# A change to a kernel

A Trainium2 kernel in raw Bass for eight cores. Each change is traced through the code before it is run; then its result is given, and at the end why.

## The inputs

The reference program's inputs, by name, type and shape, before any split over the cores:

~~~text
dense_ctx: float32 [1024, 16]
ids: int32 [1024, 32]
tbl_0: float32 [12500, 64]
tbl_1: float32 [125000, 64]
tbl_2: float32 [1250, 64]
tbl_3: float32 [125000, 64]
tbl_4: float32 [125000, 64]
tbl_5: float32 [1000, 64]
tbl_6: float32 [1250, 64]
tbl_7: float32 [1000, 64]
tbl_8: float32 [1250, 64]
tbl_9: float32 [1250, 64]
tbl_10: float32 [12500, 64]
tbl_11: float32 [1000, 64]
tbl_12: float32 [1000, 64]
tbl_13: float32 [1000, 64]
tbl_14: float32 [12500, 64]
tbl_15: float32 [1250, 64]
tbl_16: float32 [12500, 64]
tbl_17: float32 [1250, 64]
tbl_18: float32 [1250, 64]
tbl_19: float32 [1250, 64]
tbl_20: float32 [1250, 64]
tbl_21: float32 [12500, 64]
tbl_22: float32 [12500, 64]
tbl_23: float32 [1000, 64]
tbl_24: float32 [1000, 64]
tbl_25: float32 [12500, 64]
tbl_26: float32 [1000, 64]
tbl_27: float32 [1000, 64]
tbl_28: float32 [1000, 64]
tbl_29: float32 [1250, 64]
tbl_30: float32 [1250, 64]
tbl_31: float32 [1000, 64]
W_top1: float32 [208, 512]
b_top1: float32 [512]
W_top2: float32 [512, 256]
b_top2: float32 [256]
W_top3: float32 [256, 1]
L0_rec_w0: float32 [128, 1024]
L0_rec_b0: float32 [128]
L0_rec_w1: float32 [128, 2048]
L0_rec_b1: float32 [128]
~~~

## The kernel

This version passes the check below. Parts that the changes do not touch are left out, as marked.

~~~python
from contextlib import ExitStack
import numpy as np
import concourse.bass as bass
from concourse import mybir
F32 = mybir.dt.float32
F32R = mybir.dt.float32r
I32 = mybir.dt.int32
ALU = mybir.AluOpType
ACT = mybir.ActivationFunctionType
AXIS = mybir.AxisListType
CORES = 8
P = 128
FIELDS = 32
DIM = 64
HID = 64
DIRECT = 64
OUT = HID + DIRECT
N = 512
SPT = N // DIM
HALF = FIELDS // 2
GATHERS = FIELDS * SPT // P
X_ROWS = 2 * FIELDS
GROUPS = P // FIELDS
RIGHTS = FIELDS // GROUPS
UNIT = RIGHTS // 2
LEFTS = HID // FIELDS
PLAIN = (0, 0)
SPLIT = ((0, UNIT), (1, 0), (1, UNIT))
NSPLIT = len(SPLIT)
PLAINS = UNIT // 2
MIXED = UNIT - PLAINS
FIRST = 1
OTHERS = slice(0, NSPLIT, 2)
LEFT0_STEP = 4
X_SLOTS = 3
OTHER_SLOTS = 2
STACK_SLOTS = 2
PAIR_TILES = 2
ALONE = 2 * PAIR_TILES
ALONE_EARLY = 2
SETS = ((2, 3, 4), (5, 6, 7))
SET_AT = (2, 8)
PAIR_ROWS = HALF * PAIR_TILES
STACK = 3 * PAIR_ROWS
EARLY_GATHERS = 12
EARLY_WRITES = 8
KIND_ALONE = UNIT
KIND_STACK = UNIT + 1
FIRST_KINDS = UNIT + 1
KINDS = FIRST_KINDS + PAIR_TILES
def build(nc, ids, table, spreads, w0_pairs, w0_stacks, w1_blocks, W_top1, W_top2, columns, dense, out):
    S = dense.shape[1]
    DENSE = dense.shape[0]
    TILES = S // SPT
    H1, H2 = W_top1.shape[1], W_top2.shape[1]
    M1, M2 = H1 // P, H2 // P
    LOW = DIRECT + DENSE
    assert FIELDS * 2 == HID == DIM and HALF * SPT == P and TILES % PAIR_TILES == 0
    assert M1 == 2 * LEFTS and M2 == 2 and LOW <= P and TILES > EARLY_GATHERS > EARLY_WRITES
    x_dram = nc.dram_tensor("x_rows", (TILES, X_ROWS, N), F32, kind="Internal").ap()
    with ExitStack() as ctx:
        def sb(name, shape, dt=F32):
            return ctx.enter_context(nc.sbuf_tensor(name, shape, dt))
        def ps(name, shape):
            return ctx.enter_context(nc.psum_tensor(name, shape, F32))
        def sem(name):
            return ctx.enter_context(nc.semaphore(name))
        id_base = sb("id_base", [P, GATHERS * TILES + GATHERS], I32)
        table_rows = sb("table_rows", [P, GATHERS * TILES], I32)
        rows = sb("rows", [P, TILES, GATHERS, DIM])
        xrot = sb("xrot", [P, X_SLOTS, RIGHTS, N])
        xoth = sb("xoth", [P, OTHER_SLOTS, N])
        x32 = sb("x32", [FIELDS, N])
        turns = sb("turns", [FIELDS, 1 + UNIT, P])
        xlow = sb("xlow", [P, N])
        xhigh = sb("xhigh", [P, N])
        z0 = sb("z0", [P, UNIT, N])
        za = sb("za", [P, 2, N])
        zq = sb("zq", [P, N])
        zqh = sb("zqh", [P, N], F32R)
        zql = sb("zql", [P, N], F32R)
        zps = sb("zps", [P, STACK_SLOTS, N], F32R)
# ... lines 83 to 90 left out
        w0 = sb("w0", [P, KINDS, OUT])
# ... lines 92 to 97 left out
        cols = sb("cols", [P, columns.shape[1]])
# ... lines 99 to 105 left out
        flat_rows = rows[:, :, :, :].rearrange("p t g d -> p (t g d)")
        wA = flat_rows[:, 0:2 * H1].rearrange("p (k n) -> p k n", k=2)
        wB = flat_rows[:, 2 * H1:2 * H1 + M1 * H2].rearrange("p (m n) -> p m n", m=M1)
        bias0 = cols[:, 0:1]
        bias1 = cols[:, 1:2]
        biasA = cols[:, 2:2 + M1]
        biasB = cols[:, 2 + M1:2 + M1 + M2]
        wC = cols[:, 2 + M1 + M2:2 + M1 + 2 * M2]
        y0 = ps("y0", [P, N])
        other = ps("other", [P, N])
        y1 = ps("y1", [P, 2, N])
        topA = ps("topA", [P, LEFTS + MIXED, N])
        left = topA[:, 0:LEFTS, :]
        spread = [y1[:, 0, :], y1[:, 1, :]] + [topA[:, LEFTS + m, :] for m in range(2)]
        zm = topA[:, LEFTS:LEFTS + MIXED, :]
        ids_in = sem("ids_in")
        rows_known = sem("rows_known")
        gathered = [sem(f"gathered{t}") for t in range(TILES)]
        x_written = [sem(f"x_written{t}") for t in range(TILES)]
        w0_in = sem("w0_in")
        cols_in = sem("cols_in")
# ... lines 127 to 134 left out
        w1_high = sem("w1_high")
        w1_low = sem("w1_low")
        spreads_in = sem("spreads_in")
        x32_in = sem("x32_in")
        x_spread = sem("x_spread")
        x_copied = sem("x_copied")
        x_first_in = [sem(f"x_first_in{s}") for s in range(X_SLOTS)]
        x_second_in = [sem(f"x_second_in{s}") for s in range(X_SLOTS)]
        other_in = [sem(f"other_in{s}") for s in range(OTHER_SLOTS)]
        other_ready = sem("other_ready")
        alone_in = [sem(f"alone_in{t}") for t in range(ALONE)]
        alone_made = sem("alone_made")
        alone_late_made = sem("alone_late_made")
# ... lines 148 to 153 left out
        z0_made = sem("z0_made")
# ... lines 155 to 158 left out
        l0_done = sem("l0_done")
# ... lines 160 to 166 left out
        w1m_low = sem("w1m_low")
# ... lines 168 to 180 left out
        X_LOADS = GROUPS * 16
        OTHER_LOADS = GROUPS * 16
        STACK_LOADS = 3 * 16
        LEFT_PARTS = (2, 4)
        LOWER, UPPER = range(GROUPS // 2), range(GROUPS // 2, GROUPS)
        LAST = TILES - 1
        block = ctx.enter_context(nc.Block())
        def at_least(eng, s, value):
            if value > 0:
                eng.wait_ge(s, value)
        def view(ap, offset, dims):
            return bass.AP(ap.tensor, ap.offset + offset, [list(ap.ap[0])] + [list(d) for d in dims])
        def x_rows(t, row, dims):
            return bass.AP(x_dram.tensor, x_dram.offset + (t * X_ROWS + row) * N, [list(d) for d in dims])
        def set_pairs_before(k):
            return sum(len(s) for s in SETS[:k])
        def first_loads(t):
            return (t // X_SLOTS + (1 if t % X_SLOTS else 0)) * X_LOADS
        def second_loads(t):
            return (t // X_SLOTS + 1) * X_LOADS
        def load_x(eng, t, halves, groups=range(GROUPS)):
            s = t % X_SLOTS
            for h in halves:
                for g in groups:
                    src = x_rows(t, RIGHTS * g + UNIT * h, [[N, FIELDS], [1, UNIT * N]])
                    eng.dma_start(
                        xrot[FIELDS * g:FIELDS * (g + 1), s, UNIT * h:UNIT * (h + 1), :].rearrange("p j n -> p (j n)"),
                        src).then_inc((x_second_in if h else x_first_in)[s], 16)
        def load_x32(eng, g):
            mine = slice(HALF * g, HALF * (g + 1))
            eng.dma_start(x32[mine, :].rearrange("f (s d) -> f s d", d=DIM), rows[:, 0, g, :]).then_inc(x32_in, 16)
        def other_loads(t):
            return (t // OTHER_SLOTS + t % OTHER_SLOTS) * OTHER_LOADS
        def load_alone(eng, t):
            g = FIELDS * t
            for part, row in ((xlow, 0), (xhigh, HALF)):
                eng.dma_start(part[g:g + FIELDS, :],
                              x_rows(t, row, [[N, FIELDS], [1, N]])).then_inc(alone_in[t], 16)
        def write_x(eng, t, copy):
            dst = x_rows(t, copy * FIELDS, [[DIM, P], [HALF * N, GATHERS], [1, DIM]])
            eng.dma_start(dst, rows[:, t, :, :]).then_inc(x_written[t], 16)
        def load_other(eng, t, groups=range(GROUPS)):
            for g in groups:
                eng.dma_start(xoth[FIELDS * g:FIELDS * (g + 1), t % OTHER_SLOTS, :],
                              x_rows(t, LEFT0_STEP * g, [[N, FIELDS], [1, N]])).then_inc(other_in[t % OTHER_SLOTS], 16)
        @block.gpsimd
        def _(pool):
            pool.wait_ge(ids_in, 16)
            nc.gpsimd.tensor_tensor(
                table_rows[:].rearrange("p (t g) -> p t g", g=GATHERS),
                id_base[:, 0:GATHERS * TILES].rearrange("p (t g) -> p t g", g=GATHERS),
                view(id_base[:], GATHERS * TILES, [[0, TILES], [1, GATHERS]]),
                ALU.add).then_inc(rows_known, 1)
            pool.wait_ge(rows_known, 1)
            def gather(t, g):
                n = GATHERS * t + g
                pool.indirect_dma_start(
                    out=rows[:, t, g, :], out_offset=None, in_=table,
                    in_offset=bass.IndirectOffsetOnAxis(ap=table_rows[:, n:n + 1], axis=0),
                ).then_inc(gathered[t], 16)
            def low1(i, t):
                pool.wait_ge(z_high[i], t + 1)
                at_least(pool, low_done[i], t)
                nc.gpsimd.tensor_tensor(zl[:, i, :, :], z[:, i, :, :], zh[:, i, :, :].bitcast(F32),
                                        ALU.subtract).then_inc(z_low[i], 1)
            def products_alone_late():
                for t in range(ALONE):
                    pool.wait_ge(alone_in[t], 32)
                nc.gpsimd.tensor_tensor(za[:, 1, :], xlow[:], xhigh[:], ALU.mult).then_inc(alone_late_made, 1)
            def products_set(k):
                pool.wait_ge(set_in, 32 * set_pairs_before(k + 1))
                if k:
                    pool.wait_ge(set_high, k)
                    pool.wait_ge(set_low, k)
                mine = slice(0, PAIR_ROWS * len(SETS[k]))
                nc.gpsimd.tensor_tensor(zq[mine, :], xlow[mine, :], xhigh[mine, :], ALU.mult).then_inc(set_made, 1)
            def low_set(k):
                pool.wait_ge(set_high, k + 1)
                if k:
                    for s in range(STACK_SLOTS):
                        used = [n for n in range(SETS[0][0], SETS[k][0]) if n % STACK_SLOTS == s]
                        pool.wait_ge(stack_in[s], len(used) * STACK_LOADS)
                mine = slice(0, PAIR_ROWS * len(SETS[k]))
                nc.gpsimd.tensor_tensor(zql[mine, :], zq[mine, :], zqh[mine, :].bitcast(F32),
                                        ALU.subtract).then_inc(set_low, 1)
            for t in range(EARLY_GATHERS):
                for g in range(GATHERS):
                    gather(t, g)
            pool.wait_ge(alone_made, ALONE_EARLY)
            low1(FIRST, 0)
            gather(EARLY_GATHERS, 0)
            low1(0, 0)
            gather(EARLY_GATHERS, 1)
            products_alone_late()
            low1(2, 0)
            for t in range(1, TILES):
                if t in SET_AT:
                    products_set(SET_AT.index(t))
                low1(0, t)
                if t + EARLY_GATHERS < TILES:
                    gather(t + EARLY_GATHERS, 0)
                if t in SET_AT:
                    low_set(SET_AT.index(t))
                if t < LAST:
                    low1(1, t)
                if t + EARLY_GATHERS < TILES:
                    gather(t + EARLY_GATHERS, 1)
                if t < LAST:
                    low1(2, t)
        @block.sync
        def _(sp):
            sp.dma_start(id_base[:], ids).then_inc(ids_in, 16)
            def load_set(k):
                for m, n in enumerate(SETS[k]):
                    g = PAIR_ROWS * m
                    both = [[N, HALF], [X_ROWS * N, PAIR_TILES], [1, N]]
                    sp.dma_start(xlow[g:g + PAIR_ROWS, :], x_rows(PAIR_TILES * n, 0, both)).then_inc(set_in, 16)
                    sp.dma_start(xhigh[g:g + PAIR_ROWS, :], x_rows(PAIR_TILES * n, HALF, both)).then_inc(set_in, 16)
            def stack_pair(n):
                k = next(k for k, s in enumerate(SETS) if n in s)
                g = PAIR_ROWS * SETS[k].index(n)
                s = n % STACK_SLOTS
                sp.wait_ge(set_high, k + 1)
                sp.wait_ge(set_low, k + 1)
                if n > SETS[0][0] + 1:
                    sp.wait_ge(l0_done, PAIR_TILES * (n - 1))
                for part, source in enumerate((zqh, zqh, zql)):
                    sp.dma_start(zps[PAIR_ROWS * part:PAIR_ROWS * (part + 1), s, :].bitcast(F32),
                                 source[g:g + PAIR_ROWS, :].bitcast(F32)).then_inc(stack_in[s], 16)
            sp.wait_ge(gathered[0], 16 * GATHERS)
            load_x32(sp, 0)
            for copy in range(2):
                write_x(sp, 0, copy)
            sp.wait_ge(gathered[1], 16 * GATHERS)
            for copy in range(2):
                write_x(sp, 1, copy)
            sp.wait_ge(x_written[0], 32)
            load_alone(sp, 0)
            load_x(sp, 0, [1])
            sp.wait_ge(x_written[1], 32)
            load_other(sp, 1)
            load_alone(sp, 1)
            load_x(sp, 1, [0])
            for t in range(2, 4):
                sp.wait_ge(gathered[t], 16 * GATHERS)
                for copy in range(2):
                    write_x(sp, t, copy)
            load_x(sp, 1, [1])
            sp.wait_ge(x_written[2], 32)
            load_other(sp, 2)
            load_alone(sp, 2)
            sp.wait_ge(x_written[3], 32)
            load_alone(sp, 3)
            load_x(sp, 2, range(2))
            for t in range(4, EARLY_WRITES):
                sp.wait_ge(gathered[t], 16 * GATHERS)
                for copy in range(2):
                    write_x(sp, t, copy)
            for t in range(TILES):
                if t + EARLY_WRITES < TILES:
                    sp.wait_ge(gathered[t + EARLY_WRITES], 16 * GATHERS)
                    for copy in range(2):
                        write_x(sp, t + EARLY_WRITES, copy)
                if t + 1 in SET_AT:
                    k = SET_AT.index(t + 1)
                    for m in SETS[k]:
                        for u in range(PAIR_TILES * m, PAIR_TILES * (m + 1)):
                            sp.wait_ge(x_written[u], 32)
                    if k:
                        sp.wait_ge(set_made, k)
                    else:
                        sp.wait_ge(alone_made, ALONE_EARLY)
                        sp.wait_ge(alone_late_made, 1)
                    load_set(k)
                n = t // PAIR_TILES + 1
                if t % PAIR_TILES == 0 and ALONE <= PAIR_TILES * n < TILES:
                    stack_pair(n)
                if t + X_SLOTS < TILES:
                    u = t + X_SLOTS
                    sp.wait_ge(x_written[u], 32)
                    sp.wait_ge(other_ready, u - OTHER_SLOTS + 1)
                    load_other(sp, u)
                    sp.wait_ge(plain_made, t + 1)
# ... lines 364 to 380 left out
        def _(act):
            def place_other(t):
                act.wait_ge(other_in[t % OTHER_SLOTS], other_loads(t))
                act.wait_ge(z0_made, UNIT * t)
                nc.scalar.activation(other[:], xoth[:, t % OTHER_SLOTS, :], ACT.Copy).then_inc(other_ready, 1)
            def hidden_out(t, i):
                act.wait_ge(l0_done, t + 1)
                if i == 0:
                    at_least(act, plain_made, t)
                    at_least(act, mixed_made, t)
                    at_least(act, z_made[0], t)
                else:
                    at_least(act, z_made[1], t)
                    at_least(act, z_made[2], t)
                pieces = ((0, 0, HID), (HID, 0, HID)) if i == 0 else tuple(
                    (FIELDS * g, FIELDS * (1 - g % 2), FIELDS) for g in range(GROUPS))
                for dst, h, n in pieces:
                    nc.scalar.activation(left[dst:dst + n, i, :], y0[DIRECT + h:DIRECT + h + n, :], ACT.Relu,
                                         bias=bias0[DIRECT + h:DIRECT + h + n, :]).then_inc(left_ready[i], 1)
            def direct_out(t):
                act.wait_ge(l0_done, t + 1)
                nc.scalar.activation(y0[0:DIRECT, :], y0[0:DIRECT, :], ACT.Relu,
                                     bias=bias0[0:DIRECT, :]).then_inc(direct_relu, 1)
            def last_out(t):
                act.wait_ge(low_done[NSPLIT - 1], t + 1)
                nc.scalar.activation(y1[:, t % 2, :], y1[:, t % 2, :], ACT.Relu, bias=bias1).then_inc(last_relu, 1)
            def round1(i, t):
                act.wait_ge(z_made[i], t + 1)
                at_least(act, high_done[i], t)
                at_least(act, z_low[i], t)
                nc.scalar.activation(zh[:, i, :, :], z[:, i, :, :], ACT.Copy).then_inc(z_high[i], 1)
            def round_mixed(t):
                act.wait_ge(mixed_made, t + 1)
                at_least(act, mixed_high_done, t)
                at_least(act, mixed_low, t)
                nc.scalar.activation(zmh[:], zm, ACT.Copy).then_inc(mixed_high, 1)
            def round_set(k):
                act.wait_ge(set_made, k + 1)
                if k:
                    for s in range(STACK_SLOTS):
                        used = [n for n in range(SETS[0][0], SETS[k][0]) if n % STACK_SLOTS == s]
                        act.wait_ge(stack_in[s], len(used) * STACK_LOADS)
                rows_of = slice(0, PAIR_ROWS * len(SETS[k]))
                nc.scalar.activation(zqh[rows_of, :], zq[rows_of, :], ACT.Copy).then_inc(set_high, 1)
            act.dma_start(turns[:], spreads).then_inc(spreads_in, 16)
            act.wait_ge(ids_in, 16)
            nc.scalar.activation(hB[:, 0, 0:1], id_base[:, 0:1].bitcast(F32), ACT.Copy)
            act.dma_start(w0_ab, w0_pairs).then_inc(w0_in, 16)
            act.wait_ge(gathered[0], 16 * GATHERS)
            load_x32(act, 1)
            act.dma_start(w1p[:], w1_blocks[:, 0, :, :]).then_inc(w1p_in, 16)
            act.dma_start(cols[:], columns).then_inc(cols_in, 16)
            act.dma_start(w1s[:, FIRST, :, :], w1_blocks[:, 1 + FIRST, :, :]).then_inc(w1_in[0], 16)
            act.dma_start(w0_st, w0_stacks).then_inc(w0_stack_in, 16)
            act.dma_start(w1s[:, OTHERS, :, :], w1_blocks[:, 1 + OTHERS.start:1 + OTHERS.stop:OTHERS.step, :, :]).then_inc(w1_in[1], 16)
            for j in range(UNIT):
                act.wait_ge(x_spread, j + 1)
                nc.scalar.activation(xrot[:, 0, j, :], spread[j], ACT.Copy).then_inc(x_copied, 1)
            act.wait_ge(w1p_in, 16)
            nc.scalar.activation(w1mh[:], w1p[:, PLAINS:UNIT, :], ACT.Copy).then_inc(w1m_high, 1)
            act.wait_ge(w1_in[0], 16)
            nc.scalar.activation(w1h[:, FIRST, :, :], w1s[:, FIRST, :, :], ACT.Copy).then_inc(w1_high, 1)
            act.wait_ge(stack_folded, 1)
            nc.scalar.activation(wp[0:STACK, :, :], w0[0:STACK, KIND_STACK:KINDS, :], ACT.Copy).then_inc(wp_high, 1)
            act.wait_ge(w1_in[1], 16)
            nc.scalar.activation(w1h[:, OTHERS, :, :], w1s[:, OTHERS, :, :], ACT.Copy).then_inc(w1_high, 1)
            act.wait_ge(cols_in, 16)
            hidden_out(0, 0)
            place_other(1)
            direct_out(0)
            hidden_out(0, 1)
            round_mixed(0)
            round1(FIRST, 0)
            round1(0, 0)
# ... lines 455 to 458 left out
            hidden_out(1, 1)
            for t in range(1, TILES):
                round1(0, t)
                if t in SET_AT:
                    round_set(SET_AT.index(t))
                round1(1, t)
                round_mixed(t)
                if t + 2 < TILES:
                    place_other(t + 2)
                round1(2, t)
                if t + 1 < TILES:
                    direct_out(t + 1)
                    hidden_out(t + 1, 0)
                    hidden_out(t + 1, 1)
# ... lines 473 to 482 left out
            act.wait_ge(y_mm, 1)
            nc.scalar.activation(yrow[0:1, :], y1[0:1, 0, 0:S], ACT.Copy).then_inc(y_ready, 1)
        @block.vector
        def _(dve):
            def low_weights(units, n):
                dve.wait_ge(w1_high, n)
                nc.vector.tensor_tensor(w1l[:, units, :, :], w1s[:, units, :, :], w1h[:, units, :, :].bitcast(F32),
                                        ALU.subtract).then_inc(w1_low, 1)
            def low_stack():
                dve.wait_ge(wp_high, 1)
                mine = slice(PAIR_ROWS, 2 * PAIR_ROWS)
                nc.vector.tensor_tensor(wp[mine, :, :], w0[mine, KIND_STACK:KINDS, :], wp[mine, :, :].bitcast(F32),
                                        ALU.subtract).then_inc(wp_low, 1)
            def products_alone(t):
                dve.wait_ge(alone_in[t], 32)
                mine = slice(FIELDS * t, FIELDS * (t + 1))
                nc.vector.tensor_tensor(za[mine, 0, :], xlow[mine, :], xhigh[mine, :], ALU.mult).then_inc(alone_made, 1)
            def products0_start():
                dve.wait_ge(other_ready, 1)
                for j in range(UNIT):
                    dve.wait_ge(x_copied, j + 1)
                    nc.vector.tensor_tensor(z0[:, j, :], other[:], xrot[:, 0, j, :], ALU.mult).then_inc(z0_made, 1)
            def products0(t):
                s = t % X_SLOTS
                dve.wait_ge(x_first_in[s], first_loads(t))
                dve.wait_ge(other_ready, t + 1)
                dve.wait_ge(l0_done, t)
                nc.vector.tensor_tensor(z0[:], view(other[:], 0, [[0, UNIT], [1, N]]), xrot[:, s, 0:UNIT, :],
                                        ALU.mult).then_inc(z0_made, UNIT)
            def operands(unit, t):
                i, first = unit
                s = t % X_SLOTS
                dve.wait_ge(left_ready[i], (t + 1) * LEFT_PARTS[i])
                if first:
                    dve.wait_ge(x_second_in[s], second_loads(t))
                elif t:
                    dve.wait_ge(x_first_in[s], first_loads(t))
                else:
                    dve.wait_ge(x_copied, UNIT)
                return view(left[:, i, :], 0, [[0, UNIT], [1, N]]), xrot[:, s, first:first + UNIT, :]
            def products_plain(t):
                hidden, x = operands(PLAIN, t)
                at_least(dve, plain_done, t)
                nc.vector.tensor_tensor(zp[:], hidden[:, 0:PLAINS, :], x[:, 0:PLAINS, :], ALU.mult).then_inc(plain_made, 1)
            def products_mixed(t):
                hidden, x = operands(PLAIN, t)
                at_least(dve, mixed_low, t)
                nc.vector.tensor_tensor(zm, hidden[:, PLAINS:UNIT, :], x[:, PLAINS:UNIT, :],
                                        ALU.mult).then_inc(mixed_made, 1)
            def low_mixed(t):
                dve.wait_ge(mixed_high, t + 1)
                at_least(dve, mixed_low_done, t)
                nc.vector.tensor_tensor(zml[:], zm, zmh[:].bitcast(F32), ALU.subtract).then_inc(mixed_low, 1)
            def products1(i, t):
                hidden, x = operands(SPLIT[i], t)
                at_least(dve, z_low[i], t)
                nc.vector.tensor_tensor(z[:, i, :, :], hidden, x, ALU.mult).then_inc(z_made[i], 1)
            def low1(i, t):
                dve.wait_ge(z_high[i], t + 1)
                at_least(dve, low_done[i], t)
                nc.vector.tensor_tensor(zl[:, i, :, :], z[:, i, :, :], zh[:, i, :, :].bitcast(F32),
                                        ALU.subtract).then_inc(z_low[i], 1)
            def sum_direct(t):
                dve.wait_ge(direct_relu, t + 1)
                nc.vector.reduce_sum(sum_low[0:DIRECT, t * SPT:(t + 1) * SPT],
                                     y0[0:DIRECT, :].rearrange("p (a d) -> p a d", d=DIM),
                                     axis=AXIS.X).then_inc(direct_summed, 1)
            def sum_last(t):
                dve.wait_ge(last_relu, t + 1)
                nc.vector.reduce_sum(sum_high[:, t * SPT:(t + 1) * SPT],
                                     y1[:, t % 2, :].rearrange("p (a d) -> p a d", d=DIM),
                                     axis=AXIS.X).then_inc(last_summed, 1)
            dve.wait_ge(w0_in, 16)
            nc.vector.tensor_tensor(w0[:, 0:FIRST_KINDS, :], w0_ab[:, 0, :, :], w0_ab[:, 1, :, :], ALU.add).then_inc(w0_folded, 1)
            dve.wait_ge(w0_folded, 1)
            nc.vector.tensor_copy(w0[0:FIELDS, 0, :], w0_ab[0:FIELDS, 0, 0, :]).then_inc(w0_folded, 1)
            products0_start()
            products_alone(0)
            dve.wait_ge(w1m_high, 1)
            nc.vector.tensor_tensor(w1ml[:], w1p[:, PLAINS:UNIT, :], w1mh[:].bitcast(F32), ALU.subtract).then_inc(w1m_low, 1)
            low_weights(FIRST, 1)
            dve.wait_ge(w0_stack_in, 16)
            nc.vector.tensor_tensor(w0[:, KIND_STACK:KINDS, :], w0_st[:, 0, :, :], w0_st[:, 1, :, :],
                                    ALU.add).then_inc(stack_folded, 1)
            low_stack()
            low_weights(OTHERS, 2)
            products_plain(0)
            products0(1)
            products_alone(1)
            sum_direct(0)
            products_mixed(0)
            products1(FIRST, 0)
            low_mixed(0)
            products1(0, 0)
            dve.wait_ge(w1_low, 2)
            products1(2, 0)
            for t in range(1, TILES):
# ... lines 580 to 594 left out
            for m in range(1, M1, 2):
                dve.wait_ge(hA_mm, m + 1)
                nc.vector.tensor_scalar(hA[:, m, :], topA[:, m, 0:S], biasA[:, m:m + 1], 0.0, op0=ALU.add,
                                        op1=ALU.max).then_inc(hA_ready[1], 1)
        @block.tensor
        def _(pe):
            def layer0(t):
                if t:
                    for i in range(LEFTS):
                        pe.wait_ge(left_ready[i], t * LEFT_PARTS[i])
                    pe.wait_ge(direct_summed, t)
                for j in range(UNIT):
                    pe.wait_ge(z0_made, UNIT * t + j + 1)
                    nc.tensor.matmul(y0[:], w0[:, j, :], z0[:, j, :], start=(j == 0), stop=False)
                if t < ALONE:
                    late = t >= ALONE_EARLY
                    if late:
                        pe.wait_ge(alone_late_made, 1)
                    else:
                        pe.wait_ge(alone_made, t + 1)
                    mine = slice(FIELDS * t, FIELDS * t + HALF)
                    mm = nc.tensor.matmul(y0[:], w0[mine, KIND_ALONE, :], za[mine, 1 if late else 0, :],
                                          start=False, stop=True)
                else:
                    n = t // PAIR_TILES
                    s = n % STACK_SLOTS
                    pe.wait_ge(stack_in[s], len([m for m in range(SETS[0][0], n + 1) if m % STACK_SLOTS == s]) * STACK_LOADS)
                    mm = nc.tensor.matmul(y0[:], wp[0:STACK, t % PAIR_TILES, :], zps[0:STACK, s, :], start=False, stop=True)
                mm.then_inc(l0_done, 1)
            def layer1_plain(t):
                at_least(pe, last_summed, t - 1)
                pe.wait_ge(plain_made, t + 1)
                for j in range(PLAINS):
                    mm = nc.tensor.matmul(y1[:, t % 2, :], w1p[:, j, :], zp[:, j, :], start=(j == 0), stop=False)
                mm.then_inc(plain_done, 1)
            def mixed_highs(t):
                pe.wait_ge(mixed_high, t + 1)
                for j in range(MIXED):
                    for w in (w1mh, w1ml):
                        mm = nc.tensor.matmul(y1[:, t % 2, :], w[:, j, :], zmh[:, j, :], start=False, stop=False)
                mm.then_inc(mixed_high_done, 1)
            def mixed_lows(t):
                pe.wait_ge(mixed_low, t + 1)
                for j in range(MIXED):
                    mm = nc.tensor.matmul(y1[:, t % 2, :], w1mh[:, j, :], zml[:, j, :], start=False, stop=False)
                mm.then_inc(mixed_low_done, 1)
            def layer1_high(i, t):
                pe.wait_ge(z_high[i], t + 1)
                for j in range(UNIT):
                    for w in (w1h, w1l):
                        mm = nc.tensor.matmul(y1[:, t % 2, :], w[:, i, j, :], zh[:, i, j, :], start=False, stop=False)
                mm.then_inc(high_done[i], 1)
            def layer1_low(i, t):
                pe.wait_ge(z_low[i], t + 1)
                for j in range(UNIT):
                    mm = nc.tensor.matmul(y1[:, t % 2, :], w1h[:, i, j, :], zl[:, i, j, :], start=False,
                                          stop=(i == NSPLIT - 1 and j == UNIT - 1))
                mm.then_inc(low_done[i], 1)
            def spread_x():
                nc.tensor.matmul(other[:], turns[:, 0, :], x32[:],
                                 start=True, stop=True).then_inc(other_ready, 1)
                for j in range(UNIT):
                    nc.tensor.matmul(spread[j], turns[:, 1 + j, :], x32[:],
                                     start=True, stop=True).then_inc(x_spread, 1)
            pe.wait_ge(spreads_in, 16)
            pe.wait_ge(x32_in, GATHERS * 16)
            spread_x()
            pe.wait_ge(w0_folded, 2)
            layer0(0)
            pe.wait_ge(w1p_in, 16)
            layer1_plain(0)
            layer0(1)
            pe.wait_ge(w1_low, 1)
            layer1_high(FIRST, 0)
            pe.wait_ge(w1m_low, 1)
            mixed_highs(0)
            mixed_lows(0)
            layer1_low(FIRST, 0)
            pe.wait_ge(w1_low, 2)
            layer1_high(0, 0)
            layer1_high(2, 0)
            layer1_low(0, 0)
            for t in range(1, TILES):
                if t + 1 == ALONE:
                    pe.wait_ge(wp_low, 1)
                if t + 1 < TILES:
                    layer0(t + 1)
# ... lines 682 to 717 left out
def pair_fields():
    g, q = (a.reshape(P, 1) for a in np.unravel_index(np.arange(P), (GROUPS, FIELDS)))
    j = np.arange(UNIT).reshape(1, UNIT)
    left = np.broadcast_to((LEFT0_STEP * g + q) % FIELDS, (P, UNIT))
    right = (RIGHTS * g + j + q) % FIELDS
    r, tile = (a.reshape(P, 1) for a in np.unravel_index(np.arange(P) % PAIR_ROWS, (HALF, PAIR_TILES)))
    mine = (tile == np.arange(PAIR_TILES).reshape(1, PAIR_TILES)) & (np.arange(P).reshape(P, 1) < STACK)
    alone = q < HALF
    left = np.concatenate([left, np.where(alone, q, FIELDS), np.where(mine, r, FIELDS)], axis=1)
    right = np.concatenate([right, np.where(alone, q + HALF, FIELDS), np.where(mine, r + HALF, FIELDS)], axis=1)
    return left, right
def kernel(**inputs):
# ... lines 730 to 733 left out
    B = ids.shape[0]
    S = B // CORES
    TILES = S // SPT
# ... lines 737 to 740 left out
    def direct_first(w):
        return np.concatenate([w[HID:], w[:HID]], axis=0)
    w0 = direct_first(a["L0_rec_w0"]).reshape(OUT, FIELDS, FIELDS)
    w0 = np.pad(w0, ((0, 0), (0, 1), (0, 1))).transpose(1, 2, 0)
# ... lines 745 to 751 left out
    units = [w1[FIELDS * ((g + i) % LEFTS) + q, (RIGHTS * g + first + j + q) % FIELDS] for i, first in (PLAIN,) + SPLIT]
    w1_blocks = np.ascontiguousarray(np.stack(units, axis=1))
    m = np.arange(P)
    turned = [(LEFT0_STEP * (m // FIELDS) + m) % FIELDS] + [(RIGHTS * (m // FIELDS) + k + m) % FIELDS for k in range(UNIT)]
    spreads = np.stack([np.arange(FIELDS).reshape(FIELDS, 1) == f for f in turned], axis=1).astype(np.float32)
    W1 = a["W_top1"]
    W_top1 = np.concatenate([W1[:DIRECT], W1[DIRECT + OUT:], W1[DIRECT:DIRECT + OUT]], axis=0)
    W_top2 = np.ascontiguousarray(a["W_top2"])
    columns = np.concatenate([direct_first(a["L0_rec_b0"]).reshape(P, 1), a["L0_rec_b1"].reshape(P, 1),
                              a["b_top1"].reshape(-1, P).T, a["b_top2"].reshape(-1, P).T,
                              a["W_top3"].reshape(-1, P).T], axis=1)
    columns = np.ascontiguousarray(columns)
    maps = []
    for core in range(CORES):
        mine = slice(core * S, (core + 1) * S)
# ... lines 767 to 772 left out
    aps = {name: nc.dram_tensor(name, v.shape, mybir.dt.from_np(v.dtype), kind="ExternalInput").ap()
           for name, v in maps[0].items()}
    out = nc.dram_tensor("out_y", (S, 1), F32, kind="ExternalOutput").ap()
# ... lines 776 to 780 left out
~~~

## The check

Each version is built for the chip and then run in the instruction-level simulator with its race detector on. The run must end, and the outputs must be finite and agree with the reference within bounds. A version can fail by a data race, a semaphore race, a deadlock, NaN or inf, wrong values, a read of memory that it has not written, or a refusal by the build. The simulator fills memory that was never written with NaN and refuses most reads of bytes that still belong to an earlier tile.

## Change 1, to the kernel above

~~~diff
--- before.py
+++ after.py
@@ -36,14 +36,15 @@
 OTHER_SLOTS = 2
 STACK_SLOTS = 2
 PAIR_TILES = 2
+SPREAD = 2
 ALONE = 2 * PAIR_TILES
-ALONE_EARLY = 2
 SETS = ((2, 3, 4), (5, 6, 7))
-SET_AT = (2, 8)
+SET_AT = (1, 8)
 PAIR_ROWS = HALF * PAIR_TILES
 STACK = 3 * PAIR_ROWS
-EARLY_GATHERS = 12
-EARLY_WRITES = 8
+EARLY_GATHERS = 13
+EARLY_WRITES = 10
+WARM = 7
 KIND_ALONE = UNIT
 KIND_STACK = UNIT + 1
 FIRST_KINDS = UNIT + 1
@@ -70,12 +71,13 @@
         rows = sb("rows", [P, TILES, GATHERS, DIM])
         xrot = sb("xrot", [P, X_SLOTS, RIGHTS, N])
         xoth = sb("xoth", [P, OTHER_SLOTS, N])
-        x32 = sb("x32", [FIELDS, N])
-        turns = sb("turns", [FIELDS, 1 + UNIT, P])
+        turns = sb("turns", [P, UNIT + 2, P])
+        xt = sb("xt", [FIELDS, SPREAD, N])
         xlow = sb("xlow", [P, N])
         xhigh = sb("xhigh", [P, N])
         z0 = sb("z0", [P, UNIT, N])
-        za = sb("za", [P, 2, N])
+        za = sb("za", [PAIR_TILES * FIELDS, N])
+        za_early = sb("za_early", [FIELDS, SPREAD, N])
         zq = sb("zq", [P, N])
         zqh = sb("zqh", [P, N], F32R)
         zql = sb("zql", [P, N], F32R)
@@ -106,6 +108,7 @@
         flat_rows = rows[:, :, :, :].rearrange("p t g d -> p (t g d)")
         wA = flat_rows[:, 0:2 * H1].rearrange("p (k n) -> p k n", k=2)
         wB = flat_rows[:, 2 * H1:2 * H1 + M1 * H2].rearrange("p (m n) -> p m n", m=M1)
+        x32 = zps[:, 0:SPREAD, :].bitcast(F32)
         bias0 = cols[:, 0:1]
         bias1 = cols[:, 1:2]
         biasA = cols[:, 2:2 + M1]
@@ -116,7 +119,9 @@
         y1 = ps("y1", [P, 2, N])
         topA = ps("topA", [P, LEFTS + MIXED, N])
         left = topA[:, 0:LEFTS, :]
-        spread = [y1[:, 0, :], y1[:, 1, :]] + [topA[:, LEFTS + m, :] for m in range(2)]
+        spread = [[y1[:, 0, :], y1[:, 1, :], topA[:, LEFTS, :], topA[:, LEFTS + 1, :]],
+                  [y1[:, 1, :], topA[:, 1, :], y1[:, 1, :], topA[:, 1, :]]]
+        turned = [y1[0:FIELDS, 0, :], y1[0:FIELDS, 1, :]]
         zm = topA[:, LEFTS:LEFTS + MIXED, :]
         ids_in = sem("ids_in")
         rows_known = sem("rows_known")
@@ -135,7 +140,10 @@
         w1_high = sem("w1_high")
         w1_low = sem("w1_low")
         spreads_in = sem("spreads_in")
-        x32_in = sem("x32_in")
+        x32_in = [sem(f"x32_in{t}") for t in range(SPREAD)]
+        zeros_made = sem("zeros_made")
+        t_spread = sem("t_spread")
+        t_copied = sem("t_copied")
         x_spread = sem("x_spread")
         x_copied = sem("x_copied")
         x_first_in = [sem(f"x_first_in{s}") for s in range(X_SLOTS)]
@@ -195,7 +203,7 @@
         def set_pairs_before(k):
             return sum(len(s) for s in SETS[:k])
         def first_loads(t):
-            return (t // X_SLOTS + (1 if t % X_SLOTS else 0)) * X_LOADS
+            return (t // X_SLOTS + (1 if t % X_SLOTS >= SPREAD else 0)) * X_LOADS
         def second_loads(t):
             return (t // X_SLOTS + 1) * X_LOADS
         def load_x(eng, t, halves, groups=range(GROUPS)):
@@ -206,13 +214,13 @@
                     eng.dma_start(
                         xrot[FIELDS * g:FIELDS * (g + 1), s, UNIT * h:UNIT * (h + 1), :].rearrange("p j n -> p (j n)"),
                         src).then_inc((x_second_in if h else x_first_in)[s], 16)
-        def load_x32(eng, g):
+        def load_x32(eng, t, g):
             mine = slice(HALF * g, HALF * (g + 1))
-            eng.dma_start(x32[mine, :].rearrange("f (s d) -> f s d", d=DIM), rows[:, 0, g, :]).then_inc(x32_in, 16)
+            eng.dma_start(x32[mine, t, :].rearrange("f (s d) -> f s d", d=DIM), rows[:, t, g, :]).then_inc(x32_in[t], 16)
         def other_loads(t):
-            return (t // OTHER_SLOTS + t % OTHER_SLOTS) * OTHER_LOADS
+            return t // OTHER_SLOTS * OTHER_LOADS
         def load_alone(eng, t):
-            g = FIELDS * t
+            g = FIELDS * (t - SPREAD)
             for part, row in ((xlow, 0), (xhigh, HALF)):
                 eng.dma_start(part[g:g + FIELDS, :],
                               x_rows(t, row, [[N, FIELDS], [1, N]])).then_inc(alone_in[t], 16)
@@ -244,9 +252,10 @@
                 nc.gpsimd.tensor_tensor(zl[:, i, :, :], z[:, i, :, :], zh[:, i, :, :].bitcast(F32),
                                         ALU.subtract).then_inc(z_low[i], 1)
             def products_alone_late():
-                for t in range(ALONE):
+                for t in range(SPREAD, ALONE):
                     pool.wait_ge(alone_in[t], 32)
-                nc.gpsimd.tensor_tensor(za[:, 1, :], xlow[:], xhigh[:], ALU.mult).then_inc(alone_late_made, 1)
+                mine = slice(0, PAIR_TILES * FIELDS)
+                nc.gpsimd.tensor_tensor(za[:], xlow[mine, :], xhigh[mine, :], ALU.mult).then_inc(alone_late_made, 1)
             def products_set(k):
                 pool.wait_ge(set_in, 32 * set_pairs_before(k + 1))
                 if k:
@@ -266,25 +275,24 @@
             for t in range(EARLY_GATHERS):
                 for g in range(GATHERS):
                     gather(t, g)
-            pool.wait_ge(alone_made, ALONE_EARLY)
+            def gather_late(t):
+                n = GATHERS * EARLY_GATHERS + t
+                if n < GATHERS * TILES:
+                    gather(n // GATHERS, n % GATHERS)
             low1(FIRST, 0)
-            gather(EARLY_GATHERS, 0)
+            gather_late(0)
             low1(0, 0)
-            gather(EARLY_GATHERS, 1)
             products_alone_late()
             low1(2, 0)
             for t in range(1, TILES):
+                low1(0, t)
                 if t in SET_AT:
                     products_set(SET_AT.index(t))
-                low1(0, t)
-                if t + EARLY_GATHERS < TILES:
-                    gather(t + EARLY_GATHERS, 0)
+                gather_late(t)
+                if t < LAST:
+                    low1(1, t)
                 if t in SET_AT:
                     low_set(SET_AT.index(t))
-                if t < LAST:
-                    low1(1, t)
-                if t + EARLY_GATHERS < TILES:
-                    gather(t + EARLY_GATHERS, 1)
                 if t < LAST:
                     low1(2, t)
         @block.sync
@@ -308,23 +316,22 @@
                     sp.dma_start(zps[PAIR_ROWS * part:PAIR_ROWS * (part + 1), s, :].bitcast(F32),
                                  source[g:g + PAIR_ROWS, :].bitcast(F32)).then_inc(stack_in[s], 16)
             sp.wait_ge(gathered[0], 16 * GATHERS)
-            load_x32(sp, 0)
+            sp.wait_ge(zeros_made, 2)
+            load_x32(sp, 0, 0)
             for copy in range(2):
                 write_x(sp, 0, copy)
             sp.wait_ge(gathered[1], 16 * GATHERS)
+            for g in range(GATHERS):
+                load_x32(sp, 1, g)
             for copy in range(2):
                 write_x(sp, 1, copy)
             sp.wait_ge(x_written[0], 32)
-            load_alone(sp, 0)
             load_x(sp, 0, [1])
-            sp.wait_ge(x_written[1], 32)
-            load_other(sp, 1)
-            load_alone(sp, 1)
-            load_x(sp, 1, [0])
             for t in range(2, 4):
                 sp.wait_ge(gathered[t], 16 * GATHERS)
                 for copy in range(2):
                     write_x(sp, t, copy)
+            sp.wait_ge(x_written[1], 32)
             load_x(sp, 1, [1])
             sp.wait_ge(x_written[2], 32)
             load_other(sp, 2)
@@ -349,7 +356,6 @@
                     if k:
                         sp.wait_ge(set_made, k)
                     else:
-                        sp.wait_ge(alone_made, ALONE_EARLY)
                         sp.wait_ge(alone_late_made, 1)
                     load_set(k)
                 n = t // PAIR_TILES + 1
@@ -422,20 +428,28 @@
                         act.wait_ge(stack_in[s], len(used) * STACK_LOADS)
                 rows_of = slice(0, PAIR_ROWS * len(SETS[k]))
                 nc.scalar.activation(zqh[rows_of, :], zq[rows_of, :], ACT.Copy).then_inc(set_high, 1)
-            act.dma_start(turns[:], spreads).then_inc(spreads_in, 16)
+            def copy_spread(t, j):
+                act.wait_ge(x_spread, UNIT * t + j + 1)
+                nc.scalar.activation(xrot[:, t, j, :], spread[t][j], ACT.Copy).then_inc(x_copied, 1)
+            def copy_turned(t):
+                act.wait_ge(t_spread, t + 1)
+                nc.scalar.activation(xt[:, t, :], turned[t], ACT.Copy).then_inc(t_copied, 1)
+            act.dma_start(cols[:], columns).then_inc(cols_in, 16)
+            act.wait_ge(zeros_made, 1)
+            act.dma_start(turns[0:FIELDS, :, :], spreads).then_inc(spreads_in, 16)
             act.wait_ge(ids_in, 16)
             nc.scalar.activation(hB[:, 0, 0:1], id_base[:, 0:1].bitcast(F32), ACT.Copy)
             act.dma_start(w0_ab, w0_pairs).then_inc(w0_in, 16)
             act.wait_ge(gathered[0], 16 * GATHERS)
-            load_x32(act, 1)
+            act.wait_ge(zeros_made, 2)
+            load_x32(act, 0, 1)
             act.dma_start(w1p[:], w1_blocks[:, 0, :, :]).then_inc(w1p_in, 16)
-            act.dma_start(cols[:], columns).then_inc(cols_in, 16)
             act.dma_start(w1s[:, FIRST, :, :], w1_blocks[:, 1 + FIRST, :, :]).then_inc(w1_in[0], 16)
             act.dma_start(w0_st, w0_stacks).then_inc(w0_stack_in, 16)
             act.dma_start(w1s[:, OTHERS, :, :], w1_blocks[:, 1 + OTHERS.start:1 + OTHERS.stop:OTHERS.step, :, :]).then_inc(w1_in[1], 16)
             for j in range(UNIT):
-                act.wait_ge(x_spread, j + 1)
-                nc.scalar.activation(xrot[:, 0, j, :], spread[j], ACT.Copy).then_inc(x_copied, 1)
+                copy_spread(0, j)
+            copy_turned(0)
             act.wait_ge(w1p_in, 16)
             nc.scalar.activation(w1mh[:], w1p[:, PLAINS:UNIT, :], ACT.Copy).then_inc(w1m_high, 1)
             act.wait_ge(w1_in[0], 16)
@@ -446,8 +460,12 @@
             nc.scalar.activation(w1h[:, OTHERS, :, :], w1s[:, OTHERS, :, :], ACT.Copy).then_inc(w1_high, 1)
             act.wait_ge(cols_in, 16)
             hidden_out(0, 0)
-            place_other(1)
+            copy_spread(1, 0)
+            copy_spread(1, 1)
             direct_out(0)
+            copy_spread(1, 2)
+            copy_spread(1, 3)
+            copy_turned(1)
             hidden_out(0, 1)
             round_mixed(0)
             round1(FIRST, 0)
@@ -459,13 +477,13 @@
             hidden_out(1, 1)
             for t in range(1, TILES):
                 round1(0, t)
-                if t in SET_AT:
-                    round_set(SET_AT.index(t))
                 round1(1, t)
                 round_mixed(t)
                 if t + 2 < TILES:
                     place_other(t + 2)
                 round1(2, t)
+                if t in SET_AT:
+                    round_set(SET_AT.index(t))
                 if t + 1 < TILES:
                     direct_out(t + 1)
                     hidden_out(t + 1, 0)
@@ -494,14 +512,14 @@
                 nc.vector.tensor_tensor(wp[mine, :, :], w0[mine, KIND_STACK:KINDS, :], wp[mine, :, :].bitcast(F32),
                                         ALU.subtract).then_inc(wp_low, 1)
             def products_alone(t):
-                dve.wait_ge(alone_in[t], 32)
-                mine = slice(FIELDS * t, FIELDS * (t + 1))
-                nc.vector.tensor_tensor(za[mine, 0, :], xlow[mine, :], xhigh[mine, :], ALU.mult).then_inc(alone_made, 1)
-            def products0_start():
-                dve.wait_ge(other_ready, 1)
+                dve.wait_ge(t_copied, t + 1)
+                nc.vector.tensor_tensor(za_early[:, t, :], other[0:FIELDS, :], xt[:, t, :], ALU.mult).then_inc(alone_made, 1)
+            def products0_start(t):
+                dve.wait_ge(other_ready, t + 1)
+                at_least(dve, l0_done, t)
                 for j in range(UNIT):
-                    dve.wait_ge(x_copied, j + 1)
-                    nc.vector.tensor_tensor(z0[:, j, :], other[:], xrot[:, 0, j, :], ALU.mult).then_inc(z0_made, 1)
+                    dve.wait_ge(x_copied, UNIT * t + j + 1)
+                    nc.vector.tensor_tensor(z0[:, j, :], other[:], xrot[:, t, j, :], ALU.mult).then_inc(z0_made, 1)
             def products0(t):
                 s = t % X_SLOTS
                 dve.wait_ge(x_first_in[s], first_loads(t))
@@ -515,10 +533,10 @@
                 dve.wait_ge(left_ready[i], (t + 1) * LEFT_PARTS[i])
                 if first:
                     dve.wait_ge(x_second_in[s], second_loads(t))
-                elif t:
+                elif t < SPREAD:
+                    dve.wait_ge(x_copied, UNIT * (t + 1))
+                else:
                     dve.wait_ge(x_first_in[s], first_loads(t))
-                else:
-                    dve.wait_ge(x_copied, UNIT)
                 return view(left[:, i, :], 0, [[0, UNIT], [1, N]]), xrot[:, s, first:first + UNIT, :]
             def products_plain(t):
                 hidden, x = operands(PLAIN, t)
@@ -552,11 +570,14 @@
                 nc.vector.reduce_sum(sum_high[:, t * SPT:(t + 1) * SPT],
                                      y1[:, t % 2, :].rearrange("p (a d) -> p a d", d=DIM),
                                      axis=AXIS.X).then_inc(last_summed, 1)
+            nc.vector.memset(turns[:], 0.0).then_inc(zeros_made, 1)
+            nc.vector.memset(x32, 0.0).then_inc(zeros_made, 1)
+            nc.vector.memset(zq[:], 0.0).then_inc(zeros_made, 1)
             dve.wait_ge(w0_in, 16)
             nc.vector.tensor_tensor(w0[:, 0:FIRST_KINDS, :], w0_ab[:, 0, :, :], w0_ab[:, 1, :, :], ALU.add).then_inc(w0_folded, 1)
             dve.wait_ge(w0_folded, 1)
             nc.vector.tensor_copy(w0[0:FIELDS, 0, :], w0_ab[0:FIELDS, 0, 0, :]).then_inc(w0_folded, 1)
-            products0_start()
+            products0_start(0)
             products_alone(0)
             dve.wait_ge(w1m_high, 1)
             nc.vector.tensor_tensor(w1ml[:], w1p[:, PLAINS:UNIT, :], w1mh[:].bitcast(F32), ALU.subtract).then_inc(w1m_low, 1)
@@ -567,10 +588,10 @@
             low_stack()
             low_weights(OTHERS, 2)
             products_plain(0)
-            products0(1)
+            products_mixed(0)
+            products0_start(1)
             products_alone(1)
             sum_direct(0)
-            products_mixed(0)
             products1(FIRST, 0)
             low_mixed(0)
             products1(0, 0)
@@ -606,15 +627,13 @@
                 for j in range(UNIT):
                     pe.wait_ge(z0_made, UNIT * t + j + 1)
                     nc.tensor.matmul(y0[:], w0[:, j, :], z0[:, j, :], start=(j == 0), stop=False)
-                if t < ALONE:
-                    late = t >= ALONE_EARLY
-                    if late:
-                        pe.wait_ge(alone_late_made, 1)
-                    else:
-                        pe.wait_ge(alone_made, t + 1)
-                    mine = slice(FIELDS * t, FIELDS * t + HALF)
-                    mm = nc.tensor.matmul(y0[:], w0[mine, KIND_ALONE, :], za[mine, 1 if late else 0, :],
-                                          start=False, stop=True)
+                if t < SPREAD:
+                    pe.wait_ge(alone_made, t + 1)
+                    mm = nc.tensor.matmul(y0[:], w0[0:HALF, KIND_ALONE, :], za_early[0:HALF, t, :], start=False, stop=True)
+                elif t < ALONE:
+                    pe.wait_ge(alone_late_made, 1)
+                    mine = slice(FIELDS * (t - SPREAD), FIELDS * (t - SPREAD) + HALF)
+                    mm = nc.tensor.matmul(y0[:], w0[mine, KIND_ALONE, :], za[mine, :], start=False, stop=True)
                 else:
                     n = t // PAIR_TILES
                     s = n % STACK_SLOTS
@@ -650,28 +669,38 @@
                     mm = nc.tensor.matmul(y1[:, t % 2, :], w1h[:, i, j, :], zl[:, i, j, :], start=False,
                                           stop=(i == NSPLIT - 1 and j == UNIT - 1))
                 mm.then_inc(low_done[i], 1)
-            def spread_x():
-                nc.tensor.matmul(other[:], turns[:, 0, :], x32[:],
-                                 start=True, stop=True).then_inc(other_ready, 1)
+            def spread_x(t):
+                pe.wait_ge(x32_in[t], GATHERS * 16)
+                if t:
+                    pe.wait_ge(z0_made, UNIT * t)
+                    pe.wait_ge(alone_made, t)
+                nc.tensor.matmul(other[:], turns[:, 0, :], x32[:, t, :], start=True, stop=True).then_inc(other_ready, 1)
                 for j in range(UNIT):
-                    nc.tensor.matmul(spread[j], turns[:, 1 + j, :], x32[:],
-                                     start=True, stop=True).then_inc(x_spread, 1)
+                    if t:
+                        pe.wait_ge(x_copied, (2, 4, 5, 6)[j])
+                    nc.tensor.matmul(spread[t][j], turns[:, 1 + j, :], x32[:, t, :], start=True, stop=True).then_inc(x_spread, 1)
+                pe.wait_ge(x_copied, (1, 7)[t])
+                nc.tensor.matmul(turned[t], turns[:, 1 + UNIT, 0:FIELDS], x32[:, t, :], start=True, stop=True).then_inc(t_spread, 1)
+            pe.wait_ge(zeros_made, 3)
+            pe.wait_ge(ids_in, 16)
+            for _ in range(WARM):
+                nc.tensor.matmul(y1[:, 1, :], zq[:, 0:OUT], zq[:], start=True, stop=True)
             pe.wait_ge(spreads_in, 16)
-            pe.wait_ge(x32_in, GATHERS * 16)
-            spread_x()
+            spread_x(0)
             pe.wait_ge(w0_folded, 2)
             layer0(0)
+            spread_x(1)
             pe.wait_ge(w1p_in, 16)
             layer1_plain(0)
             layer0(1)
+            pe.wait_ge(w1m_low, 1)
+            mixed_highs(0)
             pe.wait_ge(w1_low, 1)
             layer1_high(FIRST, 0)
-            pe.wait_ge(w1m_low, 1)
-            mixed_highs(0)
             mixed_lows(0)
-            layer1_low(FIRST, 0)
             pe.wait_ge(w1_low, 2)
             layer1_high(0, 0)
+            layer1_low(FIRST, 0)
             layer1_high(2, 0)
             layer1_low(0, 0)
             for t in range(1, TILES):
@@ -752,7 +781,7 @@
     units = [w1[FIELDS * ((g + i) % LEFTS) + q, (RIGHTS * g + first + j + q) % FIELDS] for i, first in (PLAIN,) + SPLIT]
     w1_blocks = np.ascontiguousarray(np.stack(units, axis=1))
     m = np.arange(P)
-    turned = [(LEFT0_STEP * (m // FIELDS) + m) % FIELDS] + [(RIGHTS * (m // FIELDS) + k + m) % FIELDS for k in range(UNIT)]
+    turned = [(LEFT0_STEP * (m // FIELDS) + m) % FIELDS] + [(RIGHTS * (m // FIELDS) + k + m) % FIELDS for k in range(UNIT)] + [(HALF + m) % FIELDS]
     spreads = np.stack([np.arange(FIELDS).reshape(FIELDS, 1) == f for f in turned], axis=1).astype(np.float32)
     W1 = a["W_top1"]
     W_top1 = np.concatenate([W1[:DIRECT], W1[DIRECT + OUT:], W1[DIRECT:DIRECT + OUT]], axis=0)
~~~

### Trace

1. The hunks in diff order.
- Constants: `SPREAD = 2`, `ALONE_EARLY` removed, `SET_AT` (1, 8), `EARLY_GATHERS` 13, `EARLY_WRITES` 10, `WARM = 7`.
- SBUF: `turns` to [128, 6, 128]; `xt` and `za_early` new; `za` halved; `x32` becomes a view of `zps`.
- PSUM views: two `spread` lists (y1 banks, topA banks 1 to 3) and `turned` on y1.
- Semaphores: `x32_in` per tile, `zeros_made`, `t_spread`, `t_copied`.
- Load counts: `first_loads`, `other_loads`, `load_alone`, `load_x32`.
- Pool: late products on 64 rows, one late gather per trip, set steps moved.
- SP: tile 1's first half, its `load_other` and two `load_alone` calls removed.
- ACT: copies for tiles 0 and 1, `round_set` later.
- DVE: three memsets, `products0_start(t)`, new order.
- PE: warm-up, `spread_x(t)`, new layer 1 order.
- Host: one more spread matrix.

2. Constants. `SETS` covers pairs 2 to 7, so TILES is 16 if the sets cover every tile after the alone ones. The assertion becomes 16 > 13 > 10 and holds. `load_set(0)` is now reached at SP trip t=0 and waits for `x_written` of tiles 4 to 9. Tiles 4 to 9 are written before the loop, because `range(4, EARLY_WRITES)` ends at 9. `load_set(1)` at t=7 needs tiles 10 to 15, written at trips 0 to 5.

3. Late gathers. `n = GATHERS * EARLY_GATHERS + t` gives n=26 (tile 13, half 0) at t=0, n=27 at t=1, up to n=31 (tile 15, half 1) at t=5. SP waits for tile 13 at t=3, tile 14 at t=4 and tile 15 at t=5. Can these waits close a cycle? Tile 15's last gather follows Pool `low1(0, 5)`, which needs tile 5. Tile 5's x rows were loaded at SP t=2 and its stack at t=2. PE's preceding `layer0(6)` needs pair 3, stacked at SP t=4. `place_other(6)` uses a load from t=3. All come before SP t=5, so the printed lines show no cycle.

4. SBUF space. The net change per partition is turns +512, x32 -2048, xt +4096, za -2048 and za_early +4096, which is +4608 bytes. Large buffers (`z`, `zh`, `zl`, `hA`, `w0_ab`) are declared in left-out lines, and which of them share storage is not printed. The total cannot be formed; this stays as a residual risk of a refusal.

5. `x32` in `zps`. DVE zeros all 128 partitions of both slots and increments `zeros_made` to 2. SP and ACT wait `zeros_made` 2 before filling rows 0 to 31. PE waits `zeros_made` 3, `spreads_in` 16 and `x32_in[t]` 32, so K=128 reads only data and zeros. `turns` rows 32 to 127 are zeroed before its DMA, which waits `zeros_made` 1. When is `zps` reused? `stack_pair(2)` at SP t=2 waits `set_high` 1. ACT raises that after `copy_turned(1)`, which waited `t_spread` 2, the last matmul reading `x32`. Matmuls complete in program order by the Trainium skill's TensorE page, so all earlier reads are over too.

6. Warm-up. It reads `zq` after `zeros_made` 3 and writes y1 bank 1. The next writer of that bank is PE itself. Pool rewrites `zq` only after `set_in`, far downstream of PE results. Operands are fp32, K=128, M=128, N=512, one bank.

7. PSUM reuse in `spread_x`. Tile 0's copies bring `x_copied` to 1..4.
- `turned[0]` on y1 bank 0 waits 1, after that bank's copy.
- Tile 1, j=0 on y1 bank 1 waits 2, the copy of `spread[0][1]`.
- j=1 on topA bank 1 waits 4; `left[:, 1]` is not written yet.
- j=2 on y1 bank 1 waits 5; j=3 on topA bank 1 waits 6.
- `turned[1]` on y1 bank 1 waits 7, the copy of j=2.

Each count names exactly the previous reader. Does `hidden_out(0, 1)` overwrite topA bank 1 early? ACT issues it after `copy_spread(1, 3)`, and ACT's queue is strict FIFO. `layer1_plain(0)` on y1 bank 0 waits `plain_made` 1, and DVE reaches that after `products_alone(0)` waited `t_copied` 1. `layer1_plain(1)` is likewise behind `t_copied` 2.

8. `other`. PE's second write waits `z0_made` 4 and `alone_made` 1, so both tile 0 readers are done. `place_other(2)` waits only `z0_made` 8, yet `products_alone(1)` reads `other` afterwards. Is this a race? Its call is left out at lines 455 to 458 or nearby, but the printed `round1(FIRST, 0)` precedes that gap. It waits `z_made[1]` 1, from a `products1(FIRST, 0)` that DVE issues after `products_alone(1)`. The Trainium skill describes VectorE's queue as strict FIFO, so the increment follows the read and the bank is free.

9. The start as a wait chain. ACT copies four spreads and `turned[0]`, then weights; DVE folds weights and waits `left_ready[0]`. `hidden_out(0, 0)` needs `l0_done` 1, whose inputs are `z0_made` 4 and `alone_made` 1. PE then does `spread_x(1)`. Its j=2 needs `copy_spread(1, 0)`, placed after `hidden_out(0, 0)`; its last matmul needs `copy_spread(1, 2)`, after `direct_out(0)`, which needs only `l0_done` 1. `layer0(1)` needs `direct_summed` 1; DVE does that after `products_alone(1)`, waiting `t_copied` 2, already produced by PE. `mixed_highs(0)` and `layer1_high(FIRST, 0)` precede `mixed_lows(0)`, and DVE's `low_mixed(0)` needs only `mixed_high` 1. No engine waits for a later instruction of its own chain.

10. Counts. `first_loads`: t=2 gives 64, t=3 gives 64, t=4 gives 64, t=5 gives 128, matching removal of tile 1's first-half load. `other_loads`: t=2 and t=3 give 64, t=4 gives 128. `load_other(4)` waits `other_ready` 3, the copy of tile 2 out of slot 0. `other_ready` gets 1 and 2 from PE, then ACT behind `z0_made` 8, so the order is fixed. `operands` for t=0 and 1 waits `x_copied` 4 and 8.

11. Values. The new matrix gives row m field (16+m)%32, while `other[0:32]` holds field m, so `za_early` rows 0 to 15 are x_q·x_(q+16), as `w0[0:HALF, KIND_ALONE]` expects. Late tiles 2 and 3 use rows 0 and 32 of `za`, the product of `xlow` and `xhigh`, which `load_alone` fills at `FIELDS * (t - SPREAD)`. The operands pair one PSUM input with one SBUF input, which is legal.

12. Moved set steps. At t=1 Pool runs `products_set(0)` after `low1(0, 1)`, ACT rounds after `round1(2, 1)`, and Pool's `low_set(0)` follows `low1(1, 1)`. SP loads the set at t=0 after `alone_late_made`, which needs tile 0, tile 1's spread copies and alone tiles 2 and 3. At t=8, SP's `stack_pair(5)` waits for ACT's `round_set(1)`; before it ACT needs `place_other(10)`, loaded at SP t=7. Overwriting `zqh` waits the stack loads of pairs 2 to 4, issued at t=2, 4 and 6.

13. Weighing. No printed line gives a race, a cycle, an unwritten read or a wrong index. The riskiest new access is `products_alone(1)` reading `other` against `place_other(2)`, closed by `act.wait_ge(z_made[i], t + 1)` in `round1(FIRST, 0)`. The remaining doubt is SBUF space, +4608 bytes against an unprinted total. The forecast is a pass.

Verdict before the run: it passes the check (chance of passing: 66 in 100).

### Result

The version failed with a data race.

~~~text
RaceCondition: Single-core race (core 0)
WRITE(topA) without proper synchronization with prior op READ(topA) which is Activation instruction #25, but this WRITE is only synchronized with Activation instructions through #24.
Prior Instruction I-760 : ACT Activation wait:S[x_spread]>=8 out=[dt.float32@xrot_set+5632:[[12288, 128], [1, 512]]] in=[dt.float32@topA_set+512:[[2048, 128], [1, 512]], 0, 1, 0] func=ActivationFunctionType.Copy  update:S[x_copied]++1
Current Instruction I-764 : ACT Activation wait:S[l0_done]>=1 out=[dt.float32@topA_set+512:[[2048, 32], [1, 512]]] in=[dt.float32@y0_set+49152:[[512, 32], [1, 512]], dt.float32@cols_set+960:[[10, 32], [1, 1]], 1, 0] func=ActivationFunctionType.Relu  update:S[left_ready1]++1
~~~

## Trying a fix

I-760 is `copy_spread(1, 3)`: it waits `x_spread` 8, reads topA bank 1 and raises `x_copied` to 8. I-764 is the first piece of `hidden_out(0, 1)`, writing that bank behind `l0_done` 1. Both are ACT instructions, and their order in the queue does not prove that the read has finished. The strongest proof ACT holds comes through `copy_turned(1)`: its `t_spread` 2 follows PE's wait for `x_copied` 7, hence instruction #24, not #25. Putting topA bank 1 into `spread[1]` set this off. A repair can supply `x_copied` 8 between `copy_spread(1, 3)` and the write. A wait after `copy_turned(1)` does so once and leaves `hidden_out` unchanged for later tiles. The other printed reuses of spread banks have a counted wait.

~~~diff
--- before.py
+++ after.py
@@ -467,4 +467,5 @@
             copy_spread(1, 3)
             copy_turned(1)
+            act.wait_ge(x_copied, SPREAD * UNIT)
             hidden_out(0, 1)
             round_mixed(0)
~~~

`SPREAD * UNIT` is 8, exactly the count that `copy_spread(1, 3)` completes, so all four pieces of `hidden_out(0, 1)` are ordered after the read. The increments come from earlier ACT instructions, so the wait adds no cycle and no space. The build already fitted in SBUF. What remains is a second fault after this point, in the moved set steps or the left-out waits before the x loads; the printed counts show none, so a pass is likelier. Chance of passing: 82 in 100.

The patched version passed the check.

The pass confirms that one wait for `x_copied` 8 closes the reported race and that the check finds no second fault behind it. The patched version was not run on a chip. The patch cures the ordering and keeps the whole change. The same wait could stand inside `hidden_out`, for `i == 1` at t=0.

## Why change 1 failed

The deciding rule, as the message shows, is that issue order on ACT does not order the read before the write; a wait or an explicit drain must. Before the change layout protected these lines, since `spread` used only `y1` and `topA[:, LEFTS + m, :]`. Harm on a chip is unsettled: the Trainium skill's ScalarE page lets back-to-back ACTIVATEs overlap by about 93 ns, and `copy_turned(1)` lies between, so harm looks unlikely.

The trace in hindsight. Step 7 raised the right question and closed it wrongly: "ACT issues it after `copy_spread(1, 3)`, and ACT's queue is strict FIFO." It took issue order as completion order. Following ACT's waits up to `hidden_out(0, 1)` at t=0, direct and through PE, would have shown a count one short.

Step 7 also says that each count names exactly the previous reader. For j=1 it does not: `spread[0]` never uses `topA` bank 1, so `x_copied` 4 there guards no earlier read of that bank.

Step 8 also leans on FIFO, "so the increment follows the read", but it is not the same mistake. There ACT waits for `z_made[1]` 1, a count that VectorE raises with an instruction issued after `products_alone(1)`. The message counts an engine's instructions in order, "through #24", so such a wait covers the earlier ones too. That code is unchanged in the patched version, which the check accepted.

Step 9 calls `t_copied` 2 "already produced by PE". PE raises `t_spread` 2, and `t_copied` 2 is raised by ACT's `copy_turned(1)`; the chain still closes no cycle.

Step 13's "No printed line gives a race" is false, because it carries over step 7's close, and it called step 8's access the riskiest when the race was on `topA` bank 1.

To carry over. When a change makes a PSUM bank serve an extra copy before its usual writer, even on the same engine, find the semaphore count that the copy raises and check that the writer's waits, direct or through another engine, reach that count; in-order issue did not satisfy the detector.
